# A change to a kernel

A Trainium2 kernel in raw Bass. Each change is traced through the code before it is run; then its result is given, and at the end why.

## The inputs

From the reference program:

~~~python
kernel_name = 'mk_audio_tower_d2_tok_audfeat768_r4_07124c'
~~~

The reference program's inputs, by name, type and shape:

~~~text
x: float32 [16, 750, 192]
L0_tok_w_dw: float32 [192, 1, 7]
L0_tok_b_dw: float32 [192]
L0_tok_w_pw: float32 [192, 192, 1]
L0_tok_b_pw: float32 [192]
L0_tok_gamma: float32 [192]
L0_tok_beta: float32 [192]
L0_attn_qkv_w: float32 [576, 192]
L0_attn_proj_w: float32 [192, 192]
L0_attn_proj_b: float32 [192]
L0_attn_rel_table: float32 [129, 12]
L0_ffn_gate_weight: float32 [16, 192]
L0_ffn_Wg: float32 [16, 768, 192]
L0_ffn_Wu: float32 [16, 768, 192]
L0_ffn_Wd: float32 [16, 192, 768]
L0_ffn_Ws_g: float32 [384, 192]
L0_ffn_Ws_u: float32 [384, 192]
L0_ffn_Ws_d: float32 [192, 384]
L1_attn_w_qkv: float32 [576, 192]
L1_attn_w_proj: float32 [192, 192]
L1_attn_b_proj: float32 [192]
L1_ffn_router_w: float32 [192, 8]
L1_ffn_wi: float32 [8, 192, 768]
L1_ffn_wo: float32 [8, 768, 192]
~~~

## The kernel

This version passes the check below. Parts that the changes do not touch are left out, as marked.

~~~python
from contextlib import ExitStack
import numpy as np
import concourse.bass as bass
from concourse import mybir
F32 = mybir.dt.float32
BF16 = mybir.dt.bfloat16
I32 = mybir.dt.int32
U32 = mybir.dt.uint32
ALU = mybir.AluOpType
ACT = mybir.ActivationFunctionType
AX = mybir.AxisListType
B = 16
S_IN = 750
S = S_IN // 2
# ... lines 15 to 28 left out
EXP = 16
XROW = D + EXP
# ... lines 31 to 34 left out
XS_TILES = 56
def ge(eng, sem, n):
    if isinstance(n, int) and n <= 0:
        return
    eng.wait_ge(sem, n)
# ... lines 40 to 63 left out
class Round:
    def __init__(self, b, par, attn, tail, pre, post, prev):
        self.b, self.par, self.attn, self.tail, self.pre, self.post, self.prev = b, par, attn, tail, pre, post, prev
    def has(self, name):
        return self.post if name in POST_SLOT else self.pre
    def batch(self, name):
        return self.b - 1 if name in POST_SLOT else self.b + 1
    def before(self, name):
        n = ORDER.index(name)
        for m in range(n - 1, -1, -1):
            if BANK[ORDER[m]] == BANK[name] and self.has(ORDER[m]):
                return ORDER[m], self.batch(ORDER[m]) + 1
        if self.prev is None:
            return None
        for m in range(len(ORDER) - 1, -1, -1):
            if BANK[ORDER[m]] == BANK[name] and self.prev.has(ORDER[m]):
                return ORDER[m], self.batch(ORDER[m])
        return None
def phase1(nc, d, psS, psT, psO, psM, rounds=B):
    with ExitStack() as ctx:
# ... lines 84 to 105 left out
        wgt = sb("wgt", [DH, 2, EXP])
# ... lines 107 to 145 left out
        esc = sb("esc", [EXP, S])
        esc1 = sb("esc1", [EXP, S])
        sc = sb("sc", [128, S])
        th = sb("th", [128, S])
        ga = sb("ga", [128, S])
        hs = sb("hs", [128, NFS, S])
        h2 = sb("h2", [TT, NT, D])
        spare = sb("spare", [TT, 6])
        zero = sb("zero", [128, (SP - S) * XROW])
        ld_w, ld_x = sem("ld_w"), sem("ld_x")
        set_up = sem("set_up")
        rel_neg, va_one = sem("rel_neg"), sem("va_one")
        ready = {j: sem(f"{j}_ready") for j in ORDER}
        done = {j: sem(f"{j}_done") for j in ORDER}
        s_ready, add_done, exp_done = sem("s_ready"), sem("add_done"), sem("exp_done")
        t_ready, pt_done, av_done = sem("t_ready"), sem("pt_done"), sem("av_done")
        conv_done, relu_done = sem("conv_done"), sem("relu_done")
        st1_done, rs1_done, yn_done, h_done, hb_done = sem("st1_done"), sem("rs1_done"), sem("yn_done"), sem("h_done"), sem("hb_done")
        st2_done, rs2_done, xn_done = sem("st2_done"), sem("rs2_done"), sem("xn_done")
        o_read, o_sum, on_done = sem("o_read"), sem("o_sum"), sem("on_done")
        st3_done, rs3_done, x1_done = sem("st3_done"), sem("rs3_done"), sem("x1_done")
        th_done, esc_done, sc_done = sem("th_done"), sem("esc_done"), sem("sc_done")
        out_st, out_x1, out_h3, out_z = sem("out_st"), sem("out_x1"), sem("out_h3"), sem("out_z")
        z_set = sem("z_set")
        WEIGHTS = [(wdw, "wdw"), (bdw, "bdw"), (wpw, "wpw"), (bpw, "bpw"), (dftd, "dftd"), (dftc, "dftc"),
                   (dfts, "dfts"), (gam, "gam"), (bet, "bet"), (wq, "wq"), (wk, "wk"), (wv, "wv"),
                   (pjb, "pjb"), (wpj, "wpj"), (rel, "rel"), (wgt, "wgt"), (wsg, "wsg"), (wsu, "wsu"), (wsd, "wsd")]
        W_ALL = 16 * len(WEIGHTS)
        def run(eng, body):
            first = Round(-1, 1, False, False, True, False, None)
# ... lines 176 to 185 stand in the diff
        def units(r, slot, lag):
            u = slot - lag
            if u >= 0:
                return (r.b, u, r.par) if r.attn else None
            return (r.b - 1, u + UNITS, 1 - r.par) if r.tail else None
        blocks = ctx.enter_context(ExitStack())
        block = blocks.enter_context(nc.Block())
        @block.sync
        def _(sp):
            for t, name in WEIGHTS:
                sp.dma_start(t[:], d[name]).then_inc(ld_w, 16)
            sp.wait_ge(z_set, 1)
            for z in range(XS_TILES):
                sp.dma_start(d["xs"][z * 128:(z + 1) * 128, :], zero[:, 0:XS_W]).then_inc(out_z, 16)
            sp.dma_start(d["h3"][:, S:SP, :], zero[0:B, 0:(SP - S) * D].rearrange("p (s c) -> p s c", c=D)).then_inc(out_z, 16)
            sp.dma_start(d["x1"][:, S:SP, :], zero[0:B, :].rearrange("p (s c) -> p s c", c=XROW)).then_inc(out_z, 16)
            def body(r):
                if r.pre:
                    ge(sp, conv_done, r.b + 1)
                    sp.dma_start(xin[:], d["x"][r.b + 1]).then_inc(ld_x, 16)
                if r.post:
                    b = r.b - 1
                    sp.wait_ge(sc_done, b + 1)
                    sp.dma_start(d["st"][:, b, :], sc[0:EXP, :]).then_inc(out_st, 16)
                    sp.wait_ge(done["sct"], b + 1)
                    sp.dma_start(d["x1"][b, 0:S, :].rearrange("(t p) c -> p t c", p=TT), xrow[:]).then_inc(out_x1, 16)
                    sp.wait_ge(done["sd2"], b + 1)
                    sp.dma_start(d["h3"][b, 0:S, :].rearrange("(t p) c -> p t c", p=TT), h2[:]).then_inc(out_h3, 16)
            run(sp, body)
            sp.wait_ge(out_st, 16 * rounds)
            sp.wait_ge(out_x1, 16 * rounds)
            sp.wait_ge(out_h3, 16 * rounds)
            sp.wait_ge(out_z, 16 * (XS_TILES + 2))
        @block.gpsimd
        def _(pool):
# ... lines 221 to 235 left out
            def body(r):
                if r.post:
                    b = r.b - 1
                    par = 1 - r.par
                    ge(pool, ready["ot1"], b)
                    pool.wait_ge(o_sum, b + 1)
                    pool.tensor_tensor(on[:].rearrange("p t (h e) -> p (t h) e", e=HD),
                                       oraw[:].rearrange("p t h e -> p (t h) e")[:, :, 0:HD],
                                       rsum[:].rearrange("p t h -> p (t h)").unsqueeze(2).broadcast_to([TT, NT * H, HD]),
                                       ALU.mult).then_inc(on_done, 1)
                    pool.wait_ge(st3_done, b + 1)
                    rstd(mv3[:, :, 1], rs3).then_inc(rs3_done, 1)
                if r.pre:
                    b = r.b + 1
                    par = 1 - r.par
                    pool.wait_ge(st1_done, b + 1)
                    rstd(mv1[:, :, 1], rs1).then_inc(rs1_done, 1)
                    pool.wait_ge(yn_done, b + 1)
                    ge(pool, xn_done, b)
                    pool.tensor_tensor(yn[:], yn[:], gam[:].unsqueeze(1).broadcast_to([TT, NT, D]), ALU.mult)
                    pool.drain()
                    pool.tensor_tensor(h[:], yn[:], bet[:].unsqueeze(1).broadcast_to([TT, NT, D]), ALU.add)
                    pool.drain().then_inc(h_done, 1)
                    ge(pool, done["pj2"], b - 1)
                    pool.tensor_tensor(hb[:, par], h[:], pjb[:].unsqueeze(1).broadcast_to([TT, NT, D]),
                                       ALU.add).then_inc(hb_done, 1)
                    pool.wait_ge(st2_done, b + 1)
                    rstd(mv2[:, :, 1], rs2).then_inc(rs2_done, 1)
            pool.wait_ge(ld_w, W_ALL)
            run(pool, body)
        @block.tensor
        def _(pe):
# ... lines 268 to 283 left out
            def turn(b, u, par):
# ... lines 285 to 308 left out
            def job(r, name):
# ... lines 310 to 354 left out
                elif name == "gate":
                    pe.wait_ge(done["x1t0"], b + 1)
                    pe.wait_ge(done["x1t1"], b + 1)
                    mm = by_halves(bank[0:EXP, 0:S], lambda k: wgt[:, k, :], lambda k: x1T[:, k, :])
# ... lines 359 to 372 left out
            def body(r):
                for s in range(UNITS):
                    for lag, step in ((0, scores), (2, turn), (3, values)):
                        at = units(r, s, lag)
                        if at is not None:
                            step(*at)
                    for name in ORDER:
                        if r.has(name) and {**POST_SLOT, **PRE_SLOT}[name] == s:
                            job(r, name)
            run(pe, body)
        @block.scalar
        def _(act):
# ... lines 385 to 400 left out
            def empty(r, name):
# ... lines 402 to 427 left out
                elif name == "gate":
                    ge(act, sc_done, b)
                    i = act.activation(esc[:], bank[0:EXP, 0:S], ACT.Exp, scale=-1.0)
# ... lines 431 to 438 left out
            def body(r):
                for s in range(UNITS):
                    at = units(r, s, 1)
                    if at is not None:
                        exps(*at)
                    at = units(r, s, 2)
                    if at is not None:
                        turned(*at)
                    for name in ORDER:
                        if r.has(name) and {**POST_SLOT, **PRE_SLOT}[name] == s:
                            if name in ON_ACT:
                                empty(r, name)
                            elif name.startswith("sg"):
                                tanh(r.batch(name), int(name[2]))
                            if name in ("pw01", "pw11"):
                                relu(r.batch(name), int(name[2]))
            act.wait_ge(ld_w, W_ALL)
            run(act, body)
        @block.vector
        def _(dve):
# ... lines 459 to 501 left out
            def empty(r, name):
# ... lines 503 to 536 left out
                elif name == "sct":
                    ge(dve, out_x1, 16 * b)
                    i = dve.tensor_copy(xrow[:, :, D:XROW], bank[0:TT, 0:NT * 128].rearrange("p (t e) -> p t e", e=128)[:, :, 0:EXP])
# ... lines 540 to 561 left out
            def body(r):
                for s in range(UNITS):
# ... lines 564 to 571 left out
                    if r.post:
# ... lines 573 to 583 left out
                        if s == 14:
# ... lines 585 to 588 left out
                            dve.reciprocal(sc[0:EXP, :], esc1[:]).then_inc(sc_done, 1)
# ... lines 590 to 612 left out
            run(dve, body)
        blocks.close()
        clear(nc, sems)
CAP = B * S * 2 // EXP
NC8 = 128 // EXP
# ... lines 618 to 625 left out
def phase2(nc, d, gidx, psS, psT, psO, psM):
    with ExitStack() as ctx:
# ... lines 628 to 666 left out
        lst = sb("lst_sb", [HI, EXP, LO], I32)
        listA = sb("listA", [HI, EXP, LO])
# ... lines 669 to 686 left out
        def _(pool):
# ... lines 688 to 692 left out
            for t in range(TC):
                pool.wait_ge(hot_done, t + 1)
                ge(pool, list_acc, t - 1)
                for c in range(NC8):
                    i = pool.tensor_tensor(
                        vals[:, t % 2].rearrange("p (e c) v l -> p e c v l", c=NC8)[:, :, c, 0, :],
                        ohl[:, t % 2].rearrange("p (e c) l -> p e c l", c=NC8)[:, :, c, :],
                        tabA[:, t, c:c + 1].unsqueeze(2).broadcast_to([TT, EXP, LO]), ALU.mult)
                i.then_inc(valA_done, 1)
        @block.tensor
        def _(pe):
            pe.wait_ge(ld, 16 * 6)
            with pe.Fori(0, TOP_BIT + 1) as i:
# ... lines 706 to 720 left out
            for t in range(TC):
                pe.wait_ge(valB_done, t + 1)
                pe.wait_ge(valA_done, t + 1)
                for e in range(EXP):
# ... lines 725 to 730 left out
        def _(dve):
# ... lines 732 to 737 left out
            with dve.Fori(0, TOP_BIT + 1) as i:
# ... lines 739 to 786 left out
            for t in range(TC):
# ... lines 788 to 792 left out
                dve.tensor_tensor(
                    vals[:, t % 2].rearrange("p (e c) v l -> p e c v l", c=NC8)[:, :, :, 1, :],
                    ohl[:, t % 2].rearrange("p (e c) l -> p e c l", c=NC8),
                    tabB[:, t, :].unsqueeze(1).unsqueeze(3).broadcast_to([TT, EXP, NC8, LO]), ALU.mult)
# ... lines 797 to 805 left out
NF = F // 128
NH = 2
HT = CAP // NH
JH = NJ // NH
def phase3(nc, d, gidx, wi, wo, w_in, psS, psT, psO, psM):
    with ExitStack() as ctx:
# ... lines 812 to 833 left out
        g_ready, sg_done, hid_done = sem("g_ready"), sem("sg_done"), sem("hid_done")
        y_ready, y_done = sem("y_ready"), sem("y_done")
        NX = 2 * NH
        NP = NF * NH
# ... lines 838 to 840 left out
        def _(sp):
# ... lines 842 to 848 left out
            with sp.Fori(1, EXP // 2) as i:
# ... lines 850 to 855 left out
        def _(pool):
# ... lines 857 to 897 left out
            with pool.Fori(1, EXP // 2 - 1) as i:
                pair(i, True)
            pair(EXP // 2 - 1, False)
            pool.wait_ge(added, EXP * NJ * 16)
        @block.tensor
        def _(pe):
            pe.wait_ge(ldi, 16)
            def turn(pair, par):
# ... lines 906 to 915 left out
            def expert(pair, par):
# ... lines 917 to 919 left out
                for nh in range(NH):
                    for f in range(NF):
                        n = e * NP + nh * NF + f
# ... lines 923 to 927 left out
                        ge(pe, hid_done, n - 1)
                        for half in range(2):
                            mm = pe.matmul(psT[:, k, 0:HT], wu[:, par, half, f * 128:(f + 1) * 128],
                                           xgT[:, half, nh * HT:(nh + 1) * HT], start=(half == 0), stop=(half == 1))
                        mm.then_inc(g_ready, 1)
            def down(e, par):
                for j in range(NJ):
                    n = e * NJ + j
                    if j == 0:
                        pe.wait_ge(hid_done, e * NP + NF)
                    if j == JH:
                        pe.wait_ge(hid_done, (e + 1) * NP)
                    ge(pe, y_done, n - 1)
                    for f in range(NF):
                        mm = pe.matmul(psM[0:TT, j % 2, 0:D], hid[:, f, j * TT:(j + 1) * TT], wd[:, par, f, :],
                                       start=(f == 0), stop=(f == NF - 1))
                    mm.then_inc(y_ready, 1)
            def pair(i, more):
                expert(i, 0)
                turn(i, 1)
                down(i * 2, 0)
                expert(i, 1)
                if more:
                    turn(i + 1, 0)
                down(i * 2 + 1, 1)
            turn(0, 0)
            pair(0, True)
            with pe.Fori(1, EXP // 2 - 1) as i:
                pair(i, True)
# ... lines 957 to 970 stand in the diff
                for n in range(NX):
                    nh, half = divmod(n, 2)
                    dve.wait_ge(xt_ready, e * NX + n + 1)
                    if n == 0:
                        ge(dve, g_ready, e * NP)
                    dve.tensor_copy(xgT[:, half, nh * HT:(nh + 1) * HT], psO[0:DH, half, 0:HT]).then_inc(xt_done, 1)
            def hidden(e):
                for n in range(NP):
                    nh, f = divmod(n, NF)
                    dve.wait_ge(sg_done, e * NP + n + 1)
                    if n == 0:
                        ge(dve, y_ready, e * NJ)
                    dve.tensor_tensor(hid[:, f, nh * HT:(nh + 1) * HT], sg[:, n % 2, :], psT[:, n % 2, 0:HT],
                                      ALU.mult).then_inc(hid_done, 1)
            def outs(e, par):
                dve.wait_ge(scr_done, e + 1)
                for j in range(NJ):
                    dve.wait_ge(y_ready, e * NJ + j + 1)
                    if j == 0:
                        ge(dve, added, (e - 1) * NJ * 16)
                    dve.tensor_scalar(yo[:, par, j, :], psM[0:TT, j % 2, 0:D], scr[:, par, j:j + 1], None,
                                      ALU.mult).then_inc(y_done, 1)
            def pair(i, more):
                hidden(i * 2)
                xt_copies(i * 2 + 1)
                outs(i * 2, 0)
                hidden(i * 2 + 1)
                if more:
                    xt_copies(i * 2 + 2)
# ... lines 1000 to 1002 left out
            with dve.Fori(1, EXP // 2 - 1) as i:
                pair(i, True)
            pair(EXP // 2 - 1, False)
# ... lines 1006 to 1008 left out
TL = -(-S // S8)
# ... lines 1010 to 1013 left out
def phase4(nc, d, rows, hot8, psS, psT, psO, psM):
    with ExitStack() as ctx:
# ... lines 1016 to 1028 left out
        place = sb("place_sb", [128, TL])
# ... lines 1030 to 1040 left out
        s0 = sb("s0", [128, 128])
        sq = sb("sq", [128, D])
        ss = sb("ss", [128, H])
        ssm = sb("ssm", [128, H])
        rn = sb("rn", [128, H])
        vnp = sb("vnp", [128, H, 32])
        vnT = sb("vnT", [128, NG, 128])
        m0 = sb("m0", [H, S8])
        d0 = sb("d0", [H, 128])
        e0 = sb("e0", [128, 128])
        PT = sb("PT", [128, 4, NG, 128])
        rs = sb("rs4", [128, H])
        on = sb("on4", [128, D])
        oT = sb("oT4", [DH, 2, 128])
        stc, mvc, rsc = sb("stc", [128, 6]), sb("mvc", [128, 2]), sb("rsc", [128, 1])
        row = sb("row4", [128, 4, ROW])
        x3T = sb("x3T", [DH, 2, 128])
        nlm = sb("nlm", [128, 1])
        er = sb("er", [128, NR])
        es = sb("es", [128, 1])
        eqm = sb("eqm", [128, NR])
        cum = sb("cum", [128, NR])
        names = ["xt", "kv", "q0", "vt", "sc", "et", "av", "ot", "pj", "x3", "lg"]
        ready = {n: sem(f"{n}_rdy4") for n in names}
        ld, h_in, row_out, pool_set = sem("ld4"), [sem(f"h_in{n}") for n in range(4)], sem("row_out"), sem("pool_set4")
        sta_d, rsa_d, xn_d, hb_d = sem("sta_d"), sem("rsa_d"), sem("xn_d"), sem("hb_d")
        xT_d, k_d, v_d, s0_d, sq_d, ss_d, vnp_d = (sem(n) for n in ("xT_d", "k_d", "v_d", "s0_d", "sq_d", "ss_d", "vnp_d"))
        vt_d, d0_d, e0_d, exp_d, mask_p, mask_v, pt_d = (sem(n) for n in ("vt_d", "d0_d", "e0_d", "exp_d", "mask_p", "mask_v", "pt_d"))
        av_d, oT_d, h4_d, stc_d, rsc_d, row_d = (sem(n) for n in ("av_d", "oT_d", "h4_d", "stc_d", "rsc_d", "row_d"))
        x3_d, lg_m, lg_e, p_d, pl_d = (sem(n) for n in ("x3_d", "lg_m", "lg_e", "p_d", "pl_d"))
# ... lines 1071 to 1081 stand in the diff
        block = blocks.enter_context(nc.Block())
        @block.sync
        def _(sp):
            def load(i, r):
                sp.dma_start(hin[:, r, :], d["h3"][:, bass.ds(i * S8, S8), :]).then_inc(h_in[r], 16)
            for t, name in CONSTS:
                sp.dma_start(t[:], d[name]).then_inc(ld, 16)
            load(0, 0)
            def step(i, r, a, b, c, dd):
                if a:
                    ge(sp, hb_d, i - 2)
                    ge(sp, xn_d, i - 2)
                    load(i + 1, (r + 1) % 4)
                if dd:
                    j, q = i - 3, (r + 1) % 4
                    sp.wait_ge(p_d, j + 1)
                    sp.wait_ge(pl_d, j + 1)
                    sp.dma_start(rows[:, j, :], row[:, q, :]).then_inc(row_out, 16)
            run(sp, step)
            sp.wait_ge(row_out, 16 * TL)
        @block.gpsimd
        def _(pool):
            pool.memset(mh[:], -0.5)
            pool.memset(ep[:], EPS)
            pool.memset(va[:], 1.0)
            pool.memset(vnp[:], 0.0)
            pool.memset(s0[:], 0.0)
            pool.memset(e0[:], 0.0)
            pool.memset(row[:], 0.0)
            pool.drain().then_inc(pool_set, 1)
            pool.wait_ge(ld, 16 * len(CONSTS))
            def rstd(var, out):
                pool.tensor_tensor(out, var, ep[:], ALU.add)
                pool.drain()
                return pool.tensor_tensor(out, out, mh[:, 0:1], ALU.pow)
            def first(i):
                pool.wait_ge(sta_d, i + 1)
                rstd(mva[:, 1:2], rsa[:]).then_inc(rsa_d, 1)
            first(0)
            def step(i, r, a, b, c, dd):
                if a:
                    pool.wait_ge(xn_d, i + 1)
                    ge(pool, h4_d, i - 3)
                    pool.tensor_tensor(hb1[:, r, :], hin[:, r, :], bp1[:], ALU.add).then_inc(hb_d, 1)
                if b:
                    j = i - 1
                    pool.wait_ge(exp_d, 2 * j + 1)
                    pool.tensor_tensor(PT[:, 0:2].rearrange("p r g n -> p (r g) n"), PT[:, 0:2].rearrange("p r g n -> p (r g) n"),
                                       mask[:].unsqueeze(1).broadcast_to([128, 2 * NG, 128]), ALU.mult).then_inc(mask_p, 1)
                if a:
                    pool.wait_ge(v_d, i + 1)
                    pool.tensor_tensor(sq[:].rearrange("p (h e) -> p h e", e=HD), va[:, r, :, 0:HD], va[:, r, :, 0:HD], ALU.mult).then_inc(sq_d, 1)
                if c:
                    pool.wait_ge(stc_d, i - 2 + 1)
                    rstd(mvc[:, 1:2], rsc[:]).then_inc(rsc_d, 1)
                if a:
                    pool.wait_ge(ss_d, i + 1)
                    pool.tensor_tensor(rn[:], ssm[:], mh[:], ALU.pow)
                    pool.drain()
                    ge(pool, ready["vt"], i)
                    pool.tensor_tensor(vnp[:, :, 0:HD], va[:, r, :, 0:HD], rn[:].unsqueeze(2).broadcast_to([128, H, HD]),
# ... lines 1143 to 1149 stand in the diff
            run(pool, step)
        @block.tensor
        def _(pe):
            pe.wait_ge(ld, 16 * len(CONSTS))
            pe.wait_ge(pool_set, 1)
            def two(out, lhs, rhs):
                pe.matmul(out, lhs(0), rhs(0), start=True, stop=False)
                return pe.matmul(out, lhs(1), rhs(1), start=False, stop=True)
            def turn2(out, src):
                pe.transpose(out[0:DH, 0:128], src[:, 0:DH], ident[:])
                return pe.transpose(out[0:DH, 128:256], src[:, DH:D], ident[:])
            def step(i, r, a, b, c, dd):
                if c:
                    j, q = i - 2, (r + 2) % 4
                    pe.wait_ge(pt_d, j + 1)
                    ge(pe, h4_d, j)
                    for h in range(H):
                        mm = pe.matmul(O0[:, h * VA:(h + 1) * VA], PT[:, h % 4, h // 4, :], va[:, q, h, :], start=True, stop=True)
                    mm.then_inc(ready["av"], 1)
                if b:
                    j = i - 1
                    pe.wait_ge(vnp_d, j + 1)
                    pe.wait_ge(s0_d, j + 1)
                    ge(pe, pt_d, j)
                    for g in range(NG):
                        pe.transpose(O1[:, g * 128:(g + 1) * 128], vnp[:, 4 * g:4 * g + 4, :].rearrange("p h e -> p (h e)"), ident[:])
                    pe.transpose(O1[:, 384:512], s0[:], ident[:]).then_inc(ready["vt"], 1)
                if a:
                    pe.wait_ge(xn_d, i + 1)
                    ge(pe, v_d, i)
                    ge(pe, k_d, i)
                    turn2(M0, xn2).then_inc(ready["xt"], 1)
                if dd:
                    j, q = i - 3, (r + 1) % 4
                    pe.wait_ge(row_d, j + 1)
                    ge(pe, s0_d, TL if isinstance(i, int) else i)
                    turn2(M1, row[:, q, :]).then_inc(ready["x3"], 1)
                if c:
                    pe.wait_ge(av_d, i - 2 + 1)
                    turn2(O0, on).then_inc(ready["ot"], 1)
                if a:
                    pe.wait_ge(xT_d, i + 1)
                    two(M0[:, 0:2 * D], lambda k: xT[:, k, :], lambda k: wkv[:, k, :]).then_inc(ready["kv"], 1)
                if b:
                    pe.wait_ge(vt_d, i - 1 + 1)
                    for h in range(H):
                        g, q = divmod(h, 4)
                        bank = (psS, psT)[q // 2][:, q % 2, :]
                        v = vnT[32 * q:32 * q + HD, g, :]
# ... lines 1199 to 1205 stand in the diff
                    pe.wait_ge(x3_d, i - 3 + 1)
                    if b:
                        pe.wait_ge(d0_d, i - 1 + 1)
                    else:
                        pe.wait_ge(pt_d, TL)
                        pe.wait_ge(lg_m, i - 3)
                        pe.wait_ge(lg_e, i - 3)
                    two(O1[:, 0:NR], lambda k: x3T[:, k, :], lambda k: wr[:, k, :]).then_inc(ready["lg"], 1)
                if c:
                    pe.wait_ge(oT_d, i - 2 + 1)
                    two(O0[:, 0:D], lambda k: oT[:, k, :], lambda k: wp1[:, k, :]).then_inc(ready["pj"], 1)
                if b:
                    pe.wait_ge(e0_d, i - 1 + 1)
                    if dd:
                        pe.wait_ge(lg_e, i - 3 + 1)
                        pe.wait_ge(lg_m, i - 3 + 1)
                    pe.transpose(O1[:, 0:128], e0[:], ident[:]).then_inc(ready["et"], 1)
            run(pe, step)
        @block.scalar
        def _(act):
            def step(i, r, a, b, c, dd):
                if a:
                    act.wait_ge(ready["xt"], i + 1)
                    ge(act, ready["q0"], i)
                    act.copy(xq[:].rearrange("p k (b s) -> p k b s", s=S8),
                             M0[0:DH, 0:256].rearrange("p (k n) -> p k n", k=2)[:, :, 0:S8].unsqueeze(2).broadcast_to([DH, 2, B, S8]))
                    act.copy(xT[:].rearrange("p k n -> p (k n)"), M0[0:DH, 0:256])
                    act.drain().then_inc(xT_d, 1)
                if dd:
                    act.wait_ge(ready["x3"], i - 3 + 1)
                    ge(act, ready["lg"], i - 3)
                    act.copy(x3T[:].rearrange("p k n -> p (k n)"), M1[0:DH, 0:256]).then_inc(x3_d, 1)
                if b:
                    act.wait_ge(d0_d, i - 1 + 1)
                    ge(act, ready["et"], i - 1)
                    act.activation(e0[0:H, :], d0[:], ACT.Exp, scale=SCALE).then_inc(e0_d, 1)
                if c:
                    act.wait_ge(ready["ot"], i - 2 + 1)
                    ge(act, ready["pj"], i - 2)
                    act.copy(oT[:].rearrange("p k n -> p (k n)"), O0[0:DH, 0:256]).then_inc(oT_d, 1)
                if a:
                    act.wait_ge(ready["kv"], i + 1)
                    ge(act, s0_d, i)
                    act.copy(ksb[:], M0[:, 0:D]).then_inc(k_d, 1)
                    ge(act, ready["av"], i - 3)
                    act.copy(va[:, r, :, 0:HD], M0[:, D:2 * D].rearrange("p (h e) -> p h e", e=HD)).then_inc(v_d, 1)
                if b:
                    act.wait_ge(ready["sc"], i - 1 + 1)
                    ge(act, ready["av"], i - 1)
                    for n, ps in ((0, psS), (1, psT)):
                        act.activation(PT[:, 2 * n:2 * n + 2].rearrange("p r g n -> p r (g n)"), ps[:, :, 0:NG * 128],
                                       ACT.Exp, scale=SCALE).then_inc(exp_d, 1)
                if dd:
                    act.wait_ge(lg_m, i - 3 + 1)
                    ge(act, p_d, i - 3)
                    act.activation(er[:], O1[:, 0:NR], ACT.Exp, bias=nlm[:]).then_inc(lg_e, 1)
            run(act, step)
        @block.vector
        def _(dve):
            dve.wait_ge(pool_set, 1)
            dve.wait_ge(ld, 16 * len(CONSTS))
            def first(i, r, turn):
                dve.wait_ge(h_in[r], turn)
# ... lines 1269 to 1276 left out
            def step(i, r, a, b, c, dd):
# ... lines 1278 to 1297 left out
                if dd:
# ... lines 1299 to 1308 left out
                if a:
# ... lines 1310 to 1314 left out
                    dve.tensor_reduce(s0[:, 0:H], prod[:].rearrange("p (h e) -> p h e", e=HD), AX.X, ALU.add).then_inc(s0_d, 1)
# ... lines 1316 to 1320 left out
                if c:
                    j, q = i - 2, (r + 2) % 4
                    dve.wait_ge(ready["pj"], j + 1)
                    ge(dve, row_out, 16 * (i - 3))
                    ge(dve, hb_d, j + 1)
                    dve.tensor_tensor(row[:, q, C_H:C_H + D], O0[:, 0:D], hb1[:, q, :], ALU.add).then_inc(h4_d, 1)
                    dve.drain()
                    dve.bn_stats(stc[:], row[:, q, C_H:C_H + D])
                    dve.drain()
                    dve.bn_aggr(mvc[:], stc[:]).then_inc(stc_d, 1)
                if b:
                    j = i - 1
                    dve.wait_ge(exp_d, 2 * j + 2)
                    dve.tensor_tensor(PT[:, 2:4].rearrange("p r g n -> p (r g) n"), PT[:, 2:4].rearrange("p r g n -> p (r g) n"),
                                      mask[:].unsqueeze(1).broadcast_to([128, 2 * NG, 128]), ALU.mult).then_inc(mask_v, 1)
                    dve.wait_ge(mask_v, j + 1)
                    dve.wait_ge(mask_p, j + 1)
                    dve.wait_ge(ready["et"], j + 1)
                    for q in range(4):
                        x = dve.tensor_tensor(PT[:, q, :, 0:S8],
                                              O1[:, 0:H].rearrange("p (g r) -> p g r", r=4)[:, :, q:q + 1].broadcast_to([128, NG, S8]),
                                              mask[:, 0:S8].unsqueeze(1).broadcast_to([128, NG, S8]), ALU.mult)
                    dve.drain().then_inc(pt_d, 1)
                if c:
                    j, q = i - 2, (r + 2) % 4
                    dve.wait_ge(rsc_d, j + 1)
                    dve.tensor_scalar(row[:, q, 0:D], row[:, q, C_H:C_H + D], mvc[:, 0:1], rsc[:], ALU.subtract, ALU.mult).then_inc(row_d, 1)
                if dd:
                    j, q = i - 3, (r + 1) % 4
                    dve.wait_ge(lg_e, j + 1)
                    dve.tensor_reduce(es[:], er[:], AX.X, ALU.add)
                    dve.drain()
                    dve.reciprocal(row[:, q, C_P:C_P + 1], es[:]).then_inc(p_d, 1)
                if a:
# ... lines 1355 to 1361 stand in the diff
        clear(nc, sems)
TOK = B * S
LANES = 128
XT5 = XS_TILES
def phase5(nc, d, rows, hot8, wi, wo, w_in, psS, psT, psO, psM):
    with ExitStack() as ctx:
        def sb(name, shape, dt=F32):
            return ctx.enter_context(nc.sbuf_tensor(name, shape, dt))
        def sem(name):
            return ctx.enter_context(nc.semaphore(name))
        ident = sb("ident5", [128, 128])
        before = sb("before", [128, 128])
        ones = sb("ones5", [128, 128])
        tot = sb("tot5", [128, TL, NR])
        inc = sb("inc5", [128, NR, TL])
        cnt = sb("cnt5", [128, NR], I32)
        tls = sb("tls5", [128, NR], I32)
        tlf = sb("tlf5", [128, NR])
        cumt = sb("cumt5", [128, NR])
        base = sb("base5", [128, NR])
        offs = sb("offs5", [128, TL, NR])
        offm = sb("offm5", [128, TL, NR])
        posi = sb("posi5", [128, TL], I32)
        tix = sb("tix5", [128, XT5])
        lte = sb("lte5", [128, XT5, NR])
        tef = sb("tef5", [128, XT5])
        tei = sb("tei5", [128, XT5], I32)
        xr = sb("xr5", [128, 4, ROW])
        xT = sb("xT5", [DH, 2, 128])
        hd = sb("hd5", [128, F])
        hT = sb("hT5", [128, NF, 128])
        spare = sb("spare5", [128, 4, 2])
        yo = sb("yo5", [128, 4, D])
        oidx = sb("oidx5", [128, 4], I32)
        ld, pool_set, sums, cnts, pos_d, te_d = sem("ld5"), sem("pset5"), sem("sums5"), sem("cnts5"), sem("pos_d5"), sem("te_d5")
        sorted_, x_in, out_d = sem("sorted5"), [sem(f"x_in5{n}") for n in range(4)], [sem(f"out_d5{n}") for n in range(4)]
        held = sem("held5")
# ... lines 1399 to 1407 stand in the diff
                step(i, i % 4, i // 4, False, i <= XT5, i <= XT5 + 1, True)
        def turn_of(turn, r, lag):
            return turn if r >= lag else turn - 1
        block = ctx.enter_context(nc.Block())
        @block.sync
        def _(sp):
            sp.dma_start(ident[:], d["idn"]).then_inc(ld, 16)
            sp.dma_start(before[:], d["before"]).then_inc(ld, 16)
            sp.wait_ge(sorted_, 16 * TL)
            def step(i, r, turn, a, b, c, dd):
                if a:
                    ge(sp, y_d, i - 3)
                    sp.dma_start(xr[:, r, :], d["xs"][bass.ds(i * 128, 128), :]).then_inc(x_in[r], 16)
            run(sp, step)
        @block.gpsimd
        def _(pool):
            pool.memset(ones[:], 1.0)
            pool.memset(spare[:], 0.0)
            pool.iota(tix[:], [[1, XT5]], base=0, channel_multiplier=0, allow_small_or_imprecise_dtypes=True)
            pool.drain().then_inc(pool_set, 1)
            pool.wait_ge(pos_d, 1)
            for i in range(TL):
                pool.indirect_dma_start(out=d["xs"], out_offset=bass.IndirectOffsetOnAxis(ap=posi[:, i:i + 1], axis=0),
                                        in_=rows[:, i, :], in_offset=None).then_inc(sorted_, 16)
            def step(i, r, turn, a, b, c, dd):
                if dd:
                    q = (r + 1) % 4
                    pool.wait_ge(y_d, i - 3 + 1)
                    ge(pool, held, i - 3)
                    pool.tensor_tensor(spare[:, q, 1:2], spare[:, q, 0:1], spare[:, q, 0:1], ALU.add).then_inc(held, 1)
                    pool.indirect_dma_start(out=d["out"], out_offset=bass.IndirectOffsetOnAxis(ap=oidx[:, q:q + 1], axis=0),
                                            in_=yo[:, q, :], in_offset=None, bounds_check=TOK - 1, oob_is_err=False
                                            ).then_inc(out_d[q], 16)
            run(pool, step)
            for q in range(4):
                pool.wait_ge(out_d[q], 16 * (XT5 // 4))
        @block.tensor
        def _(pe):
# ... lines 1446 to 1448 left out
            pe.matmul(psS[:, 0, 0:TL * NR], before[:], flat, start=True, stop=True)
            pe.matmul(psT[:, 0, 0:TL * NR], ones[:], flat, start=True, stop=True).then_inc(sums, 1)
# ... lines 1451 to 1453 left out
            def step(i, r, turn, a, b, c, dd):
                if dd:
                    j = i - 3
                    e = pe.value_load(tei[0:1, bass.ds(j, 1)], min_val=0, max_val=NR - 1)
                    pe.wait_ge(t_d0, j + 1)
                    pe.wait_ge(t_d1, j + 1)
                    ge(pe, y_d, j - 1)
                    for f in range(NF):
                        mm = pe.matmul(psO[:, (r + 1) % 2, 0:D], hT[:, f, :], wo[:, f, bass.ds(e * D, D)],
                                       start=(f == 0), stop=(f == NF - 1))
                    mm.then_inc(y_r, 1)
                if c:
                    j = i - 2
                    pe.wait_ge(h_d0, j + 1)
                    pe.wait_ge(h_d1, j + 1)
                    ge(pe, t_d0, j)
                    ge(pe, t_d1, j)
                    for f in range(NF):
                        mm = pe.transpose(psT[:, f // 3, (f % 3) * 128:(f % 3 + 1) * 128], hd[:, f * 128:(f + 1) * 128], ident[:])
                    mm.then_inc(t_r, 1)
                if b:
                    j = i - 1
                    e = pe.value_load(tei[0:1, bass.ds(j, 1)], min_val=0, max_val=NR - 1)
                    pe.wait_ge(xt_d, j + 1)
                    ge(pe, h_d0, j)
                    ge(pe, h_d1, j)
                    for n in range(2):
                        for k in range(2):
                            mm = pe.matmul(psS[:, n, 0:F // 2], xT[:, k, :], wi[:, k, bass.ds(e * F + n * (F // 2), F // 2)],
                                           start=(k == 0), stop=(k == 1))
                    mm.then_inc(h_r, 1)
                if a:
                    pe.wait_ge(x_in[r], 16 * turn + 16)
                    ge(pe, xt_d, i)
                    for k in range(2):
                        mm = pe.transpose(psM[0:DH, 0, k * 128:(k + 1) * 128], xr[:, r, k * DH:(k + 1) * DH], ident[:])
                    mm.then_inc(xt_r, 1)
            run(pe, step)
        @block.scalar
        def _(act):
            def step(i, r, turn, a, b, c, dd):
                if c:
                    act.wait_ge(t_r, i - 2 + 1)
                    ge(act, y_r, i - 2)
                    act.copy(hT[:, 0:3].rearrange("p f n -> p (f n)"), psT[:, 0, 0:3 * 128]).then_inc(t_d0, 1)
                if b:
                    act.wait_ge(h_r, i - 1 + 1)
                    ge(act, t_r, i - 1)
                    act.activation(hd[:, 0:F // 2], psS[:, 0, 0:F // 2], ACT.Relu).then_inc(h_d0, 1)
                if a:
                    act.wait_ge(xt_r, i + 1)
                    ge(act, h_r, i)
                    act.copy(xT[:].rearrange("p k n -> p (k n)"), psM[0:DH, 0, 0:256]).then_inc(xt_d, 1)
            run(act, step)
        @block.vector
        def _(dve):
            dve.wait_ge(pool_set, 1)
            dve.wait_ge(sums, 1)
            dve.tensor_copy(tot[:].rearrange("p t e -> p (t e)"), psT[:, 0, 0:TL * NR])
# ... lines 1513 to 1516 left out
            dve.tensor_scalar(cnt[:], inc[:, :, TL - 1], float(LANES - 1), None, ALU.add)
# ... lines 1518 to 1526 left out
            dve.tensor_tensor(lte[:], cumt[:].unsqueeze(1).broadcast_to([128, XT5, NR]), tix[:].unsqueeze(2).broadcast_to([128, XT5, NR]), ALU.is_le)
            dve.drain()
            dve.tensor_scalar(base[:], base[:], float(LANES), None, ALU.mult)
            dve.tensor_tensor(offs[:].rearrange("p t e -> p (t e)"), offs[:].rearrange("p t e -> p (t e)"), psS[:, 0, 0:TL * NR], ALU.add)
            dve.tensor_reduce(tef[:], lte[:], AX.X, ALU.add)
            dve.drain()
            dve.tensor_tensor(offm[:], offs[:], base[:].unsqueeze(1).broadcast_to([128, TL, NR]), ALU.add)
# ... lines 1534 to 1540 left out
            def step(i, r, turn, a, b, c, dd):
                if dd:
                    j, q = i - 3, (r + 1) % 4
                    dve.wait_ge(y_r, j + 1)
                    ge(dve, out_d[q], 16 * turn_of(turn, r, 3))
                    dve.tensor_scalar(oidx[:, q:q + 1], xr[:, q, C_V:C_V + 1], -1.0, float(TOK), ALU.mult, ALU.add)
                    dve.scalar_tensor_tensor(out=yo[:, q, :], in0=psO[:, q % 2, 0:D], scalar=xr[:, q, C_P:C_P + 1],
                                             in1=xr[:, q, C_H:C_H + D], op0=ALU.mult, op1=ALU.add)
                    dve.drain().then_inc(y_d, 1)
                if c:
                    dve.wait_ge(t_r, i - 2 + 1)
                    ge(dve, y_r, i - 2)
                    dve.tensor_copy(hT[:, 3:6].rearrange("p f n -> p (f n)"), psT[:, 1, 0:3 * 128]).then_inc(t_d1, 1)
                if b:
                    dve.wait_ge(h_r, i - 1 + 1)
                    ge(dve, t_r, i - 1)
                    dve.tensor_scalar(hd[:, F // 2:F], psS[:, 1, 0:F // 2], 0.0, None, ALU.max).then_inc(h_d1, 1)
            run(dve, step)
def program(nc, d):
    with ExitStack() as ctx:
# ... lines 1561 to 1565 left out
        with nc.sbuf_tensor("gidx", [TT, EXP, NJ], I32) as gidx:
            phase2(nc, d, gidx, psS, psT, psO, psM)
            phase3(nc, d, gidx, wi, wo, w_in, psS, psT, psO, psM)
        rows = ctx.enter_context(nc.sbuf_tensor("rows", [128, TL, ROW], F32))
        hot8 = ctx.enter_context(nc.sbuf_tensor("hot8", [128, TL, NR], F32))
# ... lines 1571 to 1583 left out
def lay_out(a):
# ... lines 1585 to 1593 left out
    d = {
# ... lines 1595 to 1604 left out
        "wg": np.ascontiguousarray(a["L0_ffn_Wg"].transpose(0, 2, 1).reshape(EXP, 2, DH, F).transpose(0, 2, 1, 3)),
        "wu": np.ascontiguousarray(a["L0_ffn_Wu"].transpose(0, 2, 1).reshape(EXP, 2, DH, F).transpose(0, 2, 1, 3)),
        "wd": np.ascontiguousarray(a["L0_ffn_Wd"].transpose(0, 2, 1).reshape(EXP, NF, 128, D).transpose(0, 2, 1, 3)),
# ... lines 1608 to 1625 left out
    b, s = n[:, None] // S8, n[:, None] % S8 + S8 * np.arange(TL)
    d["place"] = np.where(s < S, TOK - (b * S + s), 0).astype(f32)
    return d
_SCRATCH = [("st", (EXP, B, S), F32), ("x1", (B, SP, XROW), F32), ("h3", (B, SP, D), F32),
            ("xs", (XS_TILES * 128, ROW), F32), ("lst", (EXP, SLOTS), I32)]
# ... lines 1631 to 1643 left out
~~~

## The check

Each version is built for the chip and then run in the instruction-level simulator with its race detector on. The run must end, and the outputs must be finite and agree with the reference within bounds. A version can fail by a data race, a semaphore race, a deadlock, NaN or inf, wrong values, a read of memory that it has not written, or a refusal by the build. The simulator fills memory that was never written with NaN and refuses most reads of bytes that still belong to an earlier tile. The race detector takes semaphore waits and drains, with what follows from them, as order. Queue order serves between TensorE's matmuls and transposes, except in the row-tile case below; on another engine it does not order a compute instruction's write after an earlier compute instruction's read, whatever the distance. It also counts as data races, when nothing orders them, two engines on one PSUM bank and 32-partition quadrant, reads included; two matmuls from different row tiles of one tiling mode into one bank and quadrant; and two Pool instructions in which different Q7 cores both read or both write the same 16 partitions, the cores being counted from each operand's start partition. A wait on an engine's compute instruction covers its earlier compute instructions. Most reads of SBUF or PSUM bytes last written under another tensor's name are refused, padding included.

## Change 1, to the kernel above

~~~diff
--- before.py
+++ after.py
@@ -176,10 +176,12 @@
             body(first)
             second = Round(0, 0, True, False, True, False, first)
             body(second)
-            with eng.Fori(0, (rounds - 2) // 2) as i:
+            body(Round(1, 1, True, True, True, True, second))
+            with eng.Fori(0, (rounds - 4) // 2) as i:
                 for n in range(2):
-                    body(Round(i * 2 + 1 + n, (1 + n) % 2, True, True, True, True, second))
+                    body(Round(i * 2 + 2 + n, n, True, True, True, True, second))
             inner = Round(rounds - 2, 0, True, True, True, True, second)
+            body(inner)
             last = Round(rounds - 1, 1, True, True, False, True, inner)
             body(last)
             body(Round(rounds, 0, False, True, False, True, last))
@@ -957,14 +959,14 @@
             pair(EXP // 2 - 1, False)
         @block.scalar
         def _(act):
-            with act.Fori(0, EXP) as e:
+            def gates(e):
                 for n in range(NP):
                     act.wait_ge(g_ready, e * NP + n + 1)
-                    if n >= 2:
-                        act.wait_ge(hid_done, e * NP + n - 1)
-                    else:
-                        act.wait_ge(hid_done, e * NP)
+                    ge(act, hid_done, e * NP + max(n - 1, 0))
                     act.activation(sg[:, n % 2, :], psS[:, n % 2, 0:HT], ACT.Silu).then_inc(sg_done, 1)
+            gates(0)
+            with act.Fori(1, EXP) as e:
+                gates(e)
         @block.vector
         def _(dve):
             def xt_copies(e):
@@ -1071,11 +1073,11 @@
         O0, O1, M0, M1 = psO[:, 0, :], psO[:, 1, :], psM[:, 0, :], psM[:, 1, :]
         CONSTS = [(ident, "idn"), (wq1, "wq1"), (wkv, "wkv"), (wp1, "wp1"), (bp1, "bp1"), (wr, "wr"), (mask, "mask"), (place, "place")]
         def run(eng, step):
-            for i in range(3):
-                step(i, i, True, i >= 1, i >= 2, False)
-            with eng.Fori(0, (TL - 3) // 4) as k:
+            for i in range(7):
+                step(i, i % 4, True, i >= 1, i >= 2, i >= 3)
+            with eng.Fori(0, (TL - 7) // 4) as k:
                 for r in range(4):
-                    step(k * 4 + 3 + r, (3 + r) % 4, True, True, True, True)
+                    step(k * 4 + 7 + r, (3 + r) % 4, True, True, True, True)
             for i in range(TL, TL + 3):
                 step(i, i % 4, False, i <= TL, i <= TL + 1, True)
         blocks = ctx.enter_context(ExitStack())
@@ -1143,7 +1145,6 @@
                                        ALU.mult).then_inc(vnp_d, 1)
                 if dd:
                     j, q = i - 3, (r + 1) % 4
-                    ge(pool, row_out, 0)
                     pool.tensor_copy(row[:, q, C_V:C_V + 1], place[:, bass.ds(j, 1)]).then_inc(pl_d, 1)
                 if a:
                     first(i + 1)
@@ -1199,7 +1200,7 @@
                         mm = pe.matmul(bank[:, g * 128:(g + 1) * 128], v, v, start=True, stop=True)
                     mm.then_inc(ready["sc"], 1)
                 if a:
-                    ge(pe, x3_d, i - 3 + 1 if dd else 0)
+                    ge(pe, x3_d, i - 3 + 1)
                     ge(pe, s0_d, i)
                     two(M1[:, 0:D], lambda k: xq[:, k, :], lambda k: wq1[:, k, :]).then_inc(ready["q0"], 1)
                 if dd:
@@ -1355,7 +1356,7 @@
                     if isinstance(i, int):
                         turn = ((i + 1) // 4) * 16 + 16
                     else:
-                        turn = ((i + 1 - (r + 1) % 4) * 4) + 16
+                        turn = (i + 1 - (r + 1) % 4) * 4 + 16
                     first(i + 1, (r + 1) % 4, turn)
             run(dve, step)
         blocks.close()
@@ -1399,9 +1400,9 @@
         xt_r, xt_d, h_r, h_d0, h_d1, t_r, t_d0, t_d1, y_r, y_d = (sem(n + "5") for n in (
             "xt_r", "xt_d", "h_r", "h_d0", "h_d1", "t_r", "t_d0", "t_d1", "y_r", "y_d"))
         def run(eng, step):
-            for i in range(4):
-                step(i, i, 0, True, i >= 1, i >= 2, i >= 3)
-            with eng.Fori(1, XT5 // 4) as k:
+            for i in range(8):
+                step(i, i % 4, i // 4, True, i >= 1, i >= 2, i >= 3)
+            with eng.Fori(2, XT5 // 4) as k:
                 for r in range(4):
                     step(k * 4 + r, r, k, True, True, True, True)
             for i in range(XT5, XT5 + 3):
~~~

### Trace

1. The diff, hunk by hunk.
   - Hunk 1 (phase 1 `run`): round 1 becomes an explicit `body(Round(1, 1, ...))`. The loop has `(rounds - 4) // 2` trips at `i * 2 + 2 + n` with parity `n`. `body(inner)` is added.
   - Hunk 2 (phase 3 scalar): the loop body becomes `gates(e)`, peeled for e = 0. It waits on `hid_done` and `g_ready` and writes `sg` from psS.
   - Hunk 3 (phase 4 `run`): 7 Python steps instead of 3, with `dd` true from i = 3. The loop has `(TL - 7) // 4` trips. Every phase 4 semaphore and buffer that `step` uses is touched.
   - Hunk 4: `ge(pool, row_out, 0)` is removed.
   - Hunk 5: `ge(pe, x3_d, i - 3 + 1)` becomes unconditional under `a` (bank M1).
   - Hunk 6: the parentheses of `turn` change (`h_in`).
   - Hunk 7 (phase 5 `run`): 8 Python steps instead of 4, and the loop starts at k = 2.

2. Hunk 1, coverage. rounds = 16. Before, the loop had 7 trips covering b = 1..14, parities 1,0,1,0. After, explicit b = 1 has parity 1. Six trips cover b = 2,3 up to 12,13, parities 0,1. Then `inner` is b = 14 with parity 0, followed by 15 and 16. Each b appears once with parity b mod 2, the same as before. `prev` is `second` for rounds 1..14 in both versions, and `before` takes the batch from `self`, so the semaphore values are the same. With an integer b = 1, a wait on `b - 1` = 0 is skipped, which a wait for 0 would pass anyway. The left-out bodies of `job` and `empty` may test types; that is not visible. In the printed lines the hunk is equivalent.

3. Hunk 2, values. For n = 0 and n = 1, `max(n - 1, 0)` is 0, giving `e * NP`. For n = 2 it gives `e * NP + 1`, which the old `e * NP + n - 1` also gave. For e = 0 with n = 0, 1, `ge` drops the wait for 0. `gates(0)` plus `Fori(1, EXP)` makes 16 experts. The two-deep `sg` slots keep their guard.

4. Hunk 3, coverage. S = 375 and `mask`/`xq` use 16 batches by S8 in 128 columns, so S8 = 8 and TL = ceil(375 / 8) = 47. The loop has (47 - 7) // 4 = 10 trips, covering i = 7..46. The slot is (3 + r) % 4: i = 7 gives 3, i = 8 gives 0, i = 46 (k = 9, r = 3) gives 2 = 46 % 4. The tail is i = 47..49. Every step runs once with the right slot.

5. What is different is that steps 3..6 now have a Python int `i` with `dd` true and `a` true. Formerly an int `i` met `dd` only in the tail, i = 47..49. Does any line separate these cases by type? Two printed lines do: `ge(pe, s0_d, TL if isinstance(i, int) else i)` in the tensor step under `dd`, and the `turn` choice in the vector step.

6. The `turn` choice: for int i = 0..6, `((i + 1) // 4) * 16 + 16` gives 16 for i + 1 = 1..3, 32 for 4..7. At i = 6 the load of tile 7 is slot 3's second DMA, so 32 is right. For i = 7 in the loop, (8 - 0) * 4 + 16 = 48, the third load of slot 0 (tiles 0, 4, 8). Hunk 6 changes only parentheses; the value is the same. This one holds.

7. The `s0_d` choice on PE at i = 3. The step runs `c` (j = 1), `b` (j = 2), then `a`'s `turn2(M0, xn2)`, then `dd`: `pe.wait_ge(row_d, 1)` and `ge(pe, s0_d, 47)`. Since 47 is a positive int, `ge` emits `wait_ge(s0_d, 47)`. In the passing version this step was in the Fori, so the value was i = 3.

8. Can `s0_d` reach 47 while PE stands there? It is incremented once per step with `a`, by the vector line `dve.tensor_reduce(s0[:, 0:H], prod[:]...).then_inc(s0_d, 1)`, so 47 needs all of steps 0..46. The lines just before that reduction are left out, but the printed ones bound the vector engine. Its step 3 has, under `c`, `dve.wait_ge(ready["pj"], j + 1)` with j = 1, so it needs `pj` = 2. PE at i = 2 has posted `pj` once. The second post is PE's step 3, `two(O0[:, 0:D], ...).then_inc(ready["pj"], 1)`, which stands after the blocked `dd` wait. So DVE cannot leave step 3, and `s0_d` is at most 4.

9. Could another engine release it? ACT at step 3 waits `ready["kv"] >= 4`; PE's `kv` for i = 3 is issued after the blocked wait too. Pool waits `v_d >= 4`, which ACT posts only after that. SP waits on `xn_d`, `p_d` and `pl_d`. No other printed line increments `s0_d`. PE's queue issues in program order and the wait sits in it, so nothing later on PE gets past. The cycle is PE on `s0_d` = 47, DVE on `pj` = 2, `pj` on PE. It holds on every schedule.

10. Hunk 4: `ge` with int 0 returned with no instruction, so removing it changes nothing. Hunk 5: for i = 0, 1, 2 the value is -2 + i <= 0 and is skipped; from i = 3 `dd` is true wherever `a` is, so i - 2 is what was waited for before.

11. Hunk 7: XT5 = 56. Python steps 0..7 have turns 0 and 1. The loop k = 2..13 covers i = 8..55. The tail is 56..58. `turn_of(turn, r, 3)`: i = 4 has r = 0, turn 1, giving 0 for slot 1's first use; i = 7 has r = 3, turn 1, giving 16 for slot 0's second. `x_in[r]` at i = 4 needs 32. No type test occurs in the printed phase 5 lines.

12. Phases 1 and 3 run earlier and come out equivalent in the printed lines. Phase 4 before i = 3 keeps its order of waits. The first fault met is the PE wait for `s0_d` >= 47 at step 3, which is certain rather than schedule-dependent. The forecast is a hang in phase 4.

Verdict before the run: it deadlocks (chance of passing: 2 in 100).

### Result

The version deadlocked.

~~~text
DeadlockException: Deadlock detected!
simulate(): machine quiescent with 45 timeline(s) still parked — deadlock:
  core 0 I-10663: parked on SemWait { wait: SyncWait { sync_type: semaphore, id: 175, ant_name: Some("p_d"), wait_mode: sem_ge_imm, wait_value: Some(1), wait_reg: None }, receive_overhead_ns: 0 }
  core 0 I-10854: parked on SemWait { wait: SyncWait { sync_type: semaphore, id: 188, ant_name: Some("exp_d"), wait_mode: sem_ge_imm, wait_value: Some(5), wait_reg: None }, receive_overhead_ns: 35 }
  core 0 I-11214: parked on SemWait { wait: SyncWait { sync_type: semaphore, id: 195, ant_name: Some("s0_d"), wait_mode: sem_ge_imm, wait_value: Some(47), wait_reg: None }, receive_overhead_ns: 29 }
[cut]
~~~

## Trying a fix

Step 7: `s0_d` parked at 47 is PE's wait in Python step 3. Pool's `exp_d` 5 and SP's `p_d` 1 are downstream; the message is cut. Test `a`, not the type: steps 3 to 6 need `i`, only the tail needs `TL`. No printed sibling errs.

~~~diff
--- before.py
+++ after.py
@@ -1184,5 +1184,5 @@
                     j, q = i - 3, (r + 1) % 4
                     pe.wait_ge(row_d, j + 1)
-                    ge(pe, s0_d, TL if isinstance(i, int) else i)
+                    ge(pe, s0_d, i if a else TL)
                     turn2(M1, row[:, q, :]).then_inc(ready["x3"], 1)
                 if c:
~~~

At i = 3 to 6 the wait becomes 3 to 6, counts posted by earlier steps, so the previous `q0` in M1 has been consumed before `x3` overwrites it. The loop still waits for `i`, and the tail, where `a` is false, for 47. The patch adds no instruction. The remaining risk is a type test in a left-out line of phase 4 or phase 1 that the hang hid; that seems unlikely. Chance of passing: 88 in 100.

The patched version passed the check.

The pass confirms the cause and that no left-out line hid a second fault from this check; the left-out type test was only named as a risk. It tested all the hunks together, so none is proven alone, and the patched version was not run on a chip. The patch cures the fault: it asks for the count due, adds no order and keeps every part of the change. That `s0_d` marks the use of `q0` in M1 rests on vector lines that are left out. No printed line shows another place to mend.

## Why change 1 failed

The deciding rule comes from the code: a wait is unsatisfiable when the increments that it still lacks come from work that waits, directly or through other engines, for a later instruction of the waiting engine's own queue.

Before the change, steps 3 to 46 ran inside the `Fori` with a non-int `i`, and only steps 47 to 49 took `TL`.

A chip would hang too (not run): the Trainium skill's page on debugging hangs lists unsatisfiable semaphore waits as a cause.

The trace in hindsight. The trace's forecast was right for the right cause. Steps 7 and 8 decided it.

Step 9 names two waits that step 3 does contain, but at which these engines do not stop. "Pool waits `v_d >= 4`": Pool at step 3 stops earlier, at `exp_d >= 2 * 2 + 1` = 5. "ACT at step 3 waits `ready["kv"] >= 4`": ACT meets `ready["x3"] >= 1` first, posted by PE only after the blocked wait. Neither alters the cycle.

The left-out vector lines may stop DVE before its `pj` wait, so step 8 gives a bound, "at most 4", and not an exact count. The hang shows that phases 1 to 3 finish ahead of it; the patched version's pass shows that all seven hunks together are sound for this check.

To carry over. When steps are peeled from a runtime loop into Python, look for each `isinstance(i, int)` choice in the step body and compute its wait value for the newly int steps, since the type may have stood for "tail".
